# A change to a kernel

A Trainium2 kernel in Tile for eight cores. Each change is traced through the code before it is run; then its result is given, and at the end why.

## The inputs

From the reference program:

~~~python
kernel_name = 'mk_xattn_ffn_d1_seqx_r8_8a40aa'
~~~

The reference program's inputs, by name, type and shape, before any split over the cores:

~~~text
x: bfloat16 [4, 256, 128]
ctx_768: bfloat16 [4, 256, 96]
L0_xattn_q_w: bfloat16 [128, 128]
L0_xattn_q_b: bfloat16 [128]
L0_xattn_kv_w: bfloat16 [96, 256]
L0_xattn_kv_b: bfloat16 [256]
L0_xattn_proj_w: bfloat16 [128, 128]
L0_xattn_proj_b: bfloat16 [128]
L0_ffn_ln1_w: bfloat16 [128]
L0_ffn_ln2_w: bfloat16 [128]
L0_ffn_Wq: bfloat16 [128, 128]
L0_ffn_bq: bfloat16 [128]
L0_ffn_Wk: bfloat16 [128, 32]
L0_ffn_bk: bfloat16 [32]
L0_ffn_Wv: bfloat16 [128, 32]
L0_ffn_bv: bfloat16 [32]
L0_ffn_qn_w: bfloat16 [8]
L0_ffn_kn_w: bfloat16 [8]
L0_ffn_Wg: bfloat16 [8, 8]
L0_ffn_bg: bfloat16 [8]
L0_ffn_Wo: bfloat16 [128, 128]
L0_ffn_bo: bfloat16 [128]
L0_ffn_Wr: bfloat16 [128, 8]
L0_ffn_br: bfloat16 [8]
L0_ffn_W1: bfloat16 [8, 128, 512]
L0_ffn_b1: bfloat16 [8, 512]
L0_ffn_W2: bfloat16 [8, 256, 128]
L0_ffn_b2: bfloat16 [8, 128]
~~~

## The kernel

This version passes the check below.

~~~python
import numpy as np
import concourse.bass as bass
from concourse import mybir
F32 = mybir.dt.float32
BF = mybir.dt.bfloat16
HF = mybir.dt.float16
U32 = mybir.dt.uint32
I32 = mybir.dt.int32
AF = mybir.ActivationFunctionType
OP = mybir.AluOpType
AX = mybir.AxisListType
NEG = -1.0e30
QC, KC = 6.25, 8.0
SHIFT = 64.0
SC = 8.0 ** -0.5
def input_shard_spec():
    ab = ("core_a", "core_b")
    return {"x": (ab, None, None), "ctx_768": (ab, None, None)}
def _core_table():
    inv = 1.0 / 10000.0 ** (np.arange(0, 8, 2, dtype=np.float32) / 8)
    t = np.arange(256, dtype=np.float32)
    f = t[:, None] * inv[None, :].astype(np.float32)
    c, s = np.cos(f), np.sin(f)
    i = np.arange(128)
    tab = np.zeros((8, 128, 208), np.float32)
    for r in range(8):
        h = r % 2
        cc, ss = c[h::2], s[h::2]
        tab[r, :, 0:4] = cc
        tab[r, :, 4:8] = cc
        tab[r, :, 8:12] = -ss
        tab[r, :, 12:16] = ss
        own = np.where(i[:, None] <= i[None, :], 0.0, NEG)
        other = np.where(2 * i[:, None] + 1 - h <= 2 * i[None, :] + h, 0.0, NEG)
        tab[r, :, 16:144] = other
        tab[r, 0:64, 144:208] = own[0:64, 0:64]
        tab[r, 64:128, 144:208] = other[0:64, 0:64]
    return tab.reshape(8 * 128, 208)
def _small_pack():
    p = np.arange(128)
    jm = ((p[:, None] // 8) % 4 == np.arange(4)[None, :]).astype(np.float32)
    iota = np.tile(np.arange(1, 9, dtype=np.float32), (128, 1))
    return np.concatenate([jm, iota], axis=1)
def _big_pack():
    p = np.arange(128)
    causal = np.where(p[:, None] <= p[None, :], 0.0, NEG).astype(np.float32)
    block = (p[:, None] // 8 == p[None, :] // 8).astype(np.float32)
    e8 = np.zeros((128, 128), np.float32)
    e8[:8] = (np.arange(8)[:, None] == p[None, :] % 8)
    return np.concatenate([causal, block, e8], axis=1)
def kernel(tc, ins, outs):
    nc = tc.nc
    with tc.sbuf_pool(name="sb", bufs=1) as sb, tc.psum_pool(name="ps", bufs=1) as ps:
        with tc.manual_schedule():
            small_d = nc.inline_tensor(_small_pack(), name="csmall")
            big_d = nc.inline_tensor(_big_pack(), name="cbig")
            core_d = nc.inline_tensor(_core_table(), name="ctab")
            tiles = _load(nc, sb, ins, (small_d, big_d, core_d))
            bad = _build(tc, nc, sb, ps, ins, outs, tiles, False)
            flag = nc.values_load(bad[0:1, 0:1], min_val=0, max_val=1 << 20, skip_runtime_bounds_check_because="a count of at most 8 * 128 * 32 head rows")
            with tc.If(flag > 0, preferred_fallthrough_block=False):
                _build(tc, nc, sb, ps, ins, outs, tiles, True)
def _load(nc, sb, ins, tables):
    W = lambda k: ins["L0_xattn_" + k]
    G = lambda k: ins["L0_ffn_" + k]
    row = lambda ap: ap[:].unsqueeze(0)
    col = lambda ap: ap[:].unsqueeze(1)
    dve, act, pool = nc.vector, nc.scalar, nc.gpsimd
    small_d, big_d, core_d = tables
    def T(shape, dt, name):
        return sb.tile(shape, dt, name=name)
    sp = nc.sync.dma_start
    x2 = T([128, 2, 128], BF, "x2")
    sp(out=x2[:], in_=ins["x"][:, :, :].rearrange("b (p t) c -> p (b t) c", t=2))
    ctx_sb = T([128, 2, 96], BF, "ctx_sb")
    act.dma_start(out=ctx_sb[:], in_=ins["ctx_768"][:, :, :].rearrange("b (p k) c -> p (b k) c", k=2))
    act.preload_act_table_set("natural_log_exp_and_others")
    wkv = T([97, 256], BF, "wkv")
    sp(out=wkv[0:96, :], in_=W("kv_w")[:, :])
    cs = T([128, 12], F32, "cs")
    sp(out=cs[:], in_=small_d[:, :])
    wq = T([128, 128], BF, "wq")
    sp(out=wq[:], in_=W("q_w")[:, :])
    zz = T([128, 128], HF, "zz")
    dve.memset(zz[:], 0.0)
    rows = T([128, 384], BF, "rows")
    dve.memset(rows[:], 0.0)
    pidv = dve.partition_id()
    wp = T([128, 128], BF, "wp")
    sp(out=wp[:], in_=W("proj_w")[:, :])
    sp(out=rows[0:1, 0:128], in_=row(W("proj_b")))
    wqkv = T([128, 192], BF, "wqkv")
    sp(out=wqkv[:, 0:128], in_=G("Wq")[:, :])
    sp(out=wqkv[:, 128:160], in_=G("Wk")[:, :])
    sp(out=wqkv[:, 160:192], in_=G("Wv")[:, :])
    ln1c = T([128, 1], BF, "ln1c")
    sp(out=ln1c[:], in_=col(G("ln1_w")))
    qkn = T([128, 2, 8], BF, "qkn")
    sp(out=qkn[:, 0, :], in_=row(G("qn_w")).to_broadcast([128, 8]))
    sp(out=qkn[:, 1, :], in_=row(G("kn_w")).to_broadcast([128, 8]))
    core = T([128, 208], F32, "core")
    w1 = T([128, 8, 512], BF, "w1")
    w1v = G("W1")[:, :, :].rearrange("e d f -> d e f")
    w2 = T([128, 2, 8, 128], BF, "w2")
    sp(out=w1[:, 0:4, :], in_=w1v[:, 0:4, :])
    bB = T([128, 192], BF, "bB")
    sp(out=bB[:, 0:128], in_=row(G("bq")).to_broadcast([128, 128]))
    sp(out=bB[:, 128:160], in_=row(G("bk")).to_broadcast([128, 32]))
    sp(out=bB[:, 160:192], in_=row(G("bv")).to_broadcast([128, 32]))
    cb = T([128, 384], F32, "cb")
    sp(out=cb[:], in_=big_d[:, :])
    sp(out=w1[:, 4:8, :], in_=w1v[:, 4:8, :])
    wg = T([128, 9], BF, "wg")
    dve.memset(wg[:], 0.0)
    sp(out=wg[0:8, 0:8], in_=G("Wg")[:, :])
    sp(out=wg[0:8, 8:9], in_=col(G("bg")))
    wo = T([128, 128], BF, "wo")
    for b in range(2):
        sp(out=wo[64 * b:64 * b + 64, :], in_=G("Wo")[:, :].rearrange("(i b d) c -> b i d c", b=2, d=8)[b])
    sp(out=rows[0:1, 128:256], in_=row(G("bo")))
    ln2c = T([128, 1], BF, "ln2c")
    sp(out=ln2c[:], in_=col(G("ln2_w")))
    wr = T([128, 8], BF, "wr")
    sp(out=wr[:], in_=G("Wr")[:, :])
    brB = T([128, 8], BF, "brB")
    sp(out=brB[:], in_=row(G("br")).to_broadcast([128, 8]))
    b1 = T([128, 512], BF, "b1")
    dve.memset(b1[:], 0.0)
    sp(out=b1[0:8, :], in_=G("b1")[:, :])
    b2 = T([128, 128], BF, "b2")
    dve.memset(b2[:], 0.0)
    sp(out=b2[0:8, :], in_=G("b2")[:, :])
    idb = T([128, 128], BF, "idb")
    idw = T([128, 192], HF, "idw")
    idh = idw[:, 64:192]
    idf = T([128, 128], F32, "idf")
    oneh = T([128, 128], HF, "oneh")
    onef = T([128, 128], BF, "onef")
    pool.memset(onef[:], 1.0)
    pool.affine_select(idb[:], onef[:], pattern=[[-1, 128]], compare_op=OP.is_equal, fill=0.0, base=0, channel_multiplier=1)
    pool.dma_start(out=wkv[96:97, :], in_=row(W("kv_b")))
    pool.dma_start(out=rows[0:1, 256:384], in_=row(W("q_b")))
    ctxT = T([97, 256], BF, "ctxT")
    pool.memset(ctxT[96:97, :], 1.0)
    pool.tensor_copy(idh, idb[:])
    pool.memset(idw[:, 0:64], 0.0)
    oh = T([128, 128], HF, "oh")
    pool.memset(oh[:, 8:128], 0.0)
    half = T([128, 1], F32, "half")
    pool.memset(half[:], -0.5)
    pool.tensor_copy(idf[:], idb[:])
    vA = T([128, 2, 16, 9], HF, "vA")
    pool.memset(vA[:], 1.0)
    vB = T([128, 3, 4, 9], HF, "vB")
    pool.memset(vB[:], 1.0)
    kz = T([128, 2, 320], HF, "kz")
    pool.memset(kz[:].bitcast(F32), 0.0)
    qh = T([128, 152], HF, "qh")
    pool.memset(qh[:, 128:152], 0.0)
    pool.memset(oneh[:], 1.0)
    pid = pool.partition_id()
    pool.dma_start(out=core[:], in_=core_d[bass.ds(pid * 128, 128), :])
    x_sb = T([128, 128], BF, "x_sb")
    xo_pool = x2[:, bass.ds(pid & 1, 1), :].rearrange("p o c -> p (o c)")
    xo = x2[:, bass.ds(pidv & 1, 1), :].rearrange("p o c -> p (o c)")
    slot = bass.ds((pidv + 1 - (pidv & 1) * 2).with_bounds(min_val=0, max_val=7), 1)
    return (xo, xo_pool, slot, idw, x_sb, ctx_sb, wkv, cs, wq, rows, wp, wqkv, ln1c, qkn, core, w1, w2, bB, cb, wg, wo, ln2c, wr, brB,
            b1, b2, idb, idh, idf, oneh, onef, zz, ctxT, oh, half, vA, vB, kz, qh)
def _build(tc, nc, sb, ps, ins, outs, tiles, safe):
    out = outs[0]
    G = lambda k: ins["L0_ffn_" + k]
    mm, tr = nc.tensor.matmul, nc.tensor.transpose
    dve, act, pool = nc.vector, nc.scalar, nc.gpsimd
    def T(shape, dt, name):
        return sb.tile(shape, dt, name=name + ("_s" if safe else ""))
    def PS(shape, dt, name, tag):
        return ps.tile(shape, dt, name=name, tag=tag, bufs=1)
    def PSS(name):
        return ps.tile([128, 2, 512], F32, name=name, tag="S", bufs=2)
    (xo, xo_pool, slot, idw, x_sb, ctx_sb, wkv, cs, wq, rows, wp, wqkv, ln1c, qkn, core, w1, w2, bB, cb, wg, wo, ln2c, wr, brB, b1, b2,
     idb, idh, idf, oneh, onef, zz, ctxT, oh, half, vA, vB, kz, qh) = tiles
    ones4 = onef[:].unsqueeze(1).to_broadcast([128, 4, 128])
    one4 = ones4[0:1]
    def warm(ap, n, own=False, width=2):
        for _ in range(0 if safe else n):
            mm(ap, zz[:], ones4[:, 0:width, :], start=own, stop=own)
    jm = cs[:, 0:4]
    iota1 = cs[:, 4:12]
    def rsq(src, n, name, scale, eps):
        a = T([128, n], F32, name + "_a")
        act.activation(a[:], src, AF.Ln, scale=scale, bias=eps)
        r = T([128, n], F32, name + "_r")
        act.activation(r[:], a[:], AF.Exp, scale=-0.5)
        return r
    st0 = T([128, 6], F32, "st0")
    dve.bn_stats(st0[:], xo)
    mv0 = T([128, 2], F32, "mv0")
    dve.bn_aggr(mv0[:], st0[:])
    p_w = PSS("p_w0")
    warm(p_w[:, 0, :], 4, True, 4)
    warm(p_w[:, 0, :], 1, True, 4)
    p_ct = [PS([96, 128], BF, "p_ct0", "m0")[:], PSS("p_ct1")[0:96, 0, 0:64].bitcast(BF)]
    for k in range(2):
        tr(p_ct[k], ctx_sb[:, k, :], idb[:])
    warm(p_w[:, 0, 0:256], 2, True)
    r0 = rsq(mv0[:, 1:2], 1, "r0", 1.0, 1e-5)
    xl = T([128, 128], HF, "xl")
    dve.tensor_scalar(xl[:], xo, mv0[:, 0:1], r0[:], OP.subtract, OP.mult)
    act.copy(ctxT[0:96, 0:128], p_ct[0])
    dve.tensor_copy(ctxT[0:96, 128:256], p_ct[1])
    xc = T([128, 128], F32, "xc")
    pool.tensor_scalar(xc[:], xo_pool, mv0[:, 0:1], None, OP.subtract)
    pool.tensor_copy(x_sb[:], xo_pool)
    p_xT = PS([128, 128], HF, "p_xT", "m1")
    tr(p_xT[:], xl[:], idh)
    p_kA = [PS([128, 128], F32, f"p_kA{k}", f"o{k}") for k in range(2)]
    for k in range(2):
        mm(p_kA[k][:], wkv[:, 0:128], ctxT[:, k * 128:(k + 1) * 128], start=True, stop=True)
    p_q = PS([128, 128], F32, "p_q", "m0")
    mm(p_q[:], rows[:, 256:384], onef[:], start=True, stop=False)
    kM = T([128, 2, 4, 128], HF, "kM")
    def clamp(dst, src, c):
        if safe:
            dve.tensor_copy(dst, src)
        else:
            dve.tensor_scalar(dst, src, -c, c, OP.max, OP.min)
    xlT = T([128, 128], HF, "xlT")
    dve.tensor_copy(xlT[:], p_xT[:])
    kc = T([128, 128], HF, "kc")
    kc1 = T([128, 128], HF, "kc1")
    clamp(kc[:], p_kA[0][:], KC)
    for j in (1, 3):
        act.activation(kM[:, 0, j, :], kc[:], AF.Copy, scale=jm[:, j:j + 1])
    dve.tensor_scalar(kM[:, 0, 0, :], kc[:], jm[:, 0:1], None, OP.mult)
    mm(p_q[:], wq[:], xlT[:], start=False, stop=True)
    qT = T([128, 128], HF, "qT")
    clamp(qT[:], p_q[:], QC)
    dve.tensor_scalar(kM[:, 0, 2, :], kc[:], jm[:, 2:3], None, OP.mult)
    clamp(kc1[:], p_kA[1][:], KC)
    for j in range(4):
        dve.tensor_scalar(kM[:, 1, j, :], kc1[:], jm[:, j:j + 1], None, OP.mult)
    lim = T([128, 5], F32, "lim")
    if not safe:
        for k, t in enumerate((kc, kc1)):
            dve.tensor_reduce(lim[:, 3 + k:4 + k], t[:], AX.X, OP.max, apply_absolute_value=True)
    p_v = PS([128, 2, 128], F32, "p_v", "m1")
    for k in range(2):
        mm(p_v[:, k, :], ctxT[:, k * 128:(k + 1) * 128], wkv[:, 128:256], start=True, stop=True)
    warm(p_w[:, 0, 0:256], 1, True)
    seen = T([128, 4], BF, "seen")
    dve.tensor_copy(vA[:, :, :, 0:8], p_v[:].rearrange("p k (h d) -> p k h d", d=8))
    P1 = T([128, 2, 16, 128], BF, "P1")
    p_ow = [PS([128, 512], F32, f"p_o{a}", f"o{a}") for a in range(2)]
    p_o = [t[:, 0:72].rearrange("p (h d) -> p h d", d=9) for t in p_ow]
    rl = T([128, 16], F32, "rl")
    o1 = T([128, 16, 8], HF, "o1")
    def true_max(name, heads):
        nmx = T([128, 16], F32, name + "_n")
        for h in range(16):
            p_tok = PS([128, 2, 128], F32, f"{name}_t{h}", "o1")
            heads(h, p_tok)
            m2_ = T([128, 2], F32, f"{name}_m{h}")
            dve.tensor_reduce(m2_[:], p_tok[:], AX.X, OP.max)
            dve.tensor_tensor(nmx[:, h:h + 1], m2_[:, 0:1], m2_[:, 1:2], OP.max)
        dve.tensor_scalar(nmx[:], nmx[:], -1.0, None, OP.mult)
        p_mT = PS([16, 128], F32, name + "_p", "o1")
        mm(p_mT[:], nmx[:], idf[:], start=True, stop=True)
        mT = T([128, 128], F32, name + "_T")
        dve.memset(mT[:], 0.0)
        dve.tensor_copy(mT[0:16, :], p_mT[:])
        spread = T([128, 16, 128], F32, name + "_s")
        pool.affine_select(spread[:], mT[:].unsqueeze(1).to_broadcast([128, 16, 128]), pattern=[[-1, 16], [0, 128]], compare_op=OP.is_equal, fill=0.0, base=0, channel_multiplier=1)
        return spread
    if safe:
        onesf = T([128, 128], F32, "onesf")
        pool.memset(onesf[:], 1.0)
        def heads1(h, p_tok):
            sl = slice(32 * (h // 4), 32 * (h // 4) + 32)
            mm(p_tok[:], qT[sl, :], kM[sl, :, h % 4, :], start=True, stop=True)
        max1 = true_max("max1", heads1)
    def s1(k, gp):
        p_s = PSS(f"s{gp}{k}")
        for j in range(4):
            for gg in range(2):
                g = 2 * gp + gg
                sl = slice(32 * g, 32 * g + 32)
                mm(p_s[:, gg, j * 128:(j + 1) * 128], kM[sl, k, j, :], qT[sl, :], start=True, stop=not safe)
        for gg in range(2 if safe else 0):
            g = 2 * gp + gg
            mm(p_s[:, gg, :].rearrange("p (j n) -> p j n", j=4), onesf[:], max1[:, 4 * g:4 * g + 4, :], start=False, stop=True)
        act.activation(P1[:, k, 8 * gp:8 * gp + 8, :].rearrange("p h n -> p (h n)"), p_s[:].rearrange("p a f -> p (a f)"), AF.Exp, scale=SC, bias=0.0 if safe else -SHIFT)
    def pv(po, P, V, k, gp):
        for h in range(8):
            mm(po[gp][:, h, :], P[:, k, 8 * gp + h, :], V(k, 8 * gp + h), start=False, stop=(k == 1 and h == 7))
    def norm_heads(po, r, o, gp):
        a = 8 * gp
        dve.reciprocal(r[:, a:a + 8], po[gp][:, :, 8])
        dve.tensor_tensor(o[:, a:a + 8, :], po[gp][:, :, 0:8], r[:, a:a + 8].unsqueeze(2).to_broadcast([128, 8, 8]), OP.mult)
    def opened(w):
        mm(w[:, 0:256], zz[:], ones4[:, 0:2, :], start=True, stop=False)
    v1 = lambda k, h: vA[:, k, h, :]
    s1(0, 0)
    s1(0, 1)
    opened(p_ow[1])
    w1a = p_ow[1][:, 0:256]
    warm(w1a, 2)
    p_x1 = PS([128, 128], F32, "p_x1", "m0")
    mm(p_x1[:], idf[:], xc[:], start=True, stop=False)
    s1(1, 0)
    p_x1T = PS([128, 128], F32, "p_x1T", "m1")
    mm(p_x1T[:], xc[:], idf[:], start=True, stop=False)
    wps = T([128, 1], F32, "wps")
    wpm = T([128, 1], F32, "wpm")
    wpc = T([128, 128], HF, "wpc")
    pbs = T([128, 1], F32, "pbs")
    pbm = T([128, 1], F32, "pbm")
    pbc = T([128, 128], HF, "pbc")
    for w_, s_, m_, c_ in ((rows[:, 0:128], pbs, pbm, pbc), (wp[:], wps, wpm, wpc)):
        dve.tensor_reduce(s_[:], w_, AX.X, OP.add)
        dve.tensor_scalar(m_[:], s_[:], 1.0 / 128, None, OP.mult)
        dve.tensor_scalar(c_[:], w_, m_[:], None, OP.subtract)
    okk = T([128, 3], F32, "okk")
    fit2 = T([128, 1], F32, "fit2")
    if safe:
        dve.memset(fit2[:], 1.0)
    else:
        for a, t in enumerate((qT[:], qkn[:, 0, :], qkn[:, 1, :])):
            dve.tensor_reduce(lim[:, a:a + 1], t, AX.X, OP.max, apply_absolute_value=True)
        dve.tensor_tensor(okk[:, 2:3], lim[:, 1:2], lim[:, 2:3], OP.mult)
        dve.tensor_scalar(fit2[:], okk[:, 2:3], 80.0 / (8.0 * SC), None, OP.is_lt)
    dve.tensor_copy(seen[:, 0:2], bB[:, 127:129])
    dve.tensor_copy(seen[:, 2:3], bB[:, 160:161])
    opened(p_ow[0])
    pv(p_o, P1, v1, 0, 0)
    s1(1, 1)
    warm(w1a, 1)
    pv(p_o, P1, v1, 0, 1)
    warm(w1a, 1)
    mm(p_x1[:], oneh[:], pbc[:], start=False, stop=False)
    mm(p_x1T[:], pbc[:], oneh[:], start=False, stop=False)
    pv(p_o, P1, v1, 1, 0)
    norm_heads(p_o, rl, o1, 0)
    warm(w1a, 2)
    pv(p_o, P1, v1, 1, 1)
    p_w = PSS("p_w1")
    w1b = p_w[:, 0, 0:256]
    warm(w1b, 3, True)
    ln1f = T([128, 1], F32, "ln1f")
    pool.tensor_copy(ln1f[:], ln1c[:])
    wl = T([128, 192], HF, "wl")
    pool.tensor_scalar(wl[:], wqkv[:], ln1f[:], None, OP.mult)
    cidx = T([128, 8, 128], HF, "cidx")
    pool.tensor_tensor(cidx[:], idh.unsqueeze(1).to_broadcast([128, 8, 128]), iota1.unsqueeze(2).to_broadcast([128, 8, 128]), OP.mult)
    qkf = T([128, 2, 8], F32, "qkf")
    pool.tensor_scalar(qkf[:, 0, :], qkn[:, 0, :], SC, fit2[:], OP.mult, OP.mult)
    pool.tensor_copy(qkf[:, 1, :], qkn[:, 1, :])
    rope = T([128, 2, 20, 8], HF, "rope")
    for t in range(2):
        tb = core[:, 8 * t:8 * t + 8].unsqueeze(1)
        pool.tensor_tensor(rope[:, t, 0:16, :], tb.to_broadcast([128, 16, 8]), qkf[:, 0:1, :].to_broadcast([128, 16, 8]), OP.mult)
        pool.tensor_tensor(rope[:, t, 16:20, :], tb.to_broadcast([128, 4, 8]), qkf[:, 1:2, :].to_broadcast([128, 4, 8]), OP.mult)
    caus = T([128, 128], BF, "caus")
    pool.tensor_copy(caus[:], cb[:, 0:128])
    cor2 = T([128, 192], BF, "cor2")
    pool.tensor_copy(cor2[:], core[:, 16:208])
    blk = cb[:, 128:256]
    e8 = T([128, 128], BF, "e8")
    pool.tensor_copy(e8[:], cb[:, 256:384])
    norm_heads(p_o, rl, o1, 1)
    p_oT = PS([128, 128], HF, "p_oT", "o0")
    tr(p_oT[:], o1[:].rearrange("p h d -> p (h d)"), idh)
    warm(w1b, 2, True)
    oT = T([128, 128], HF, "oT")
    dve.tensor_copy(oT[:], p_oT[:])
    mm(p_x1[:], oT[:], wpc[:], start=False, stop=True)
    mm(p_x1T[:], wpc[:], oT[:], start=False, stop=True)
    warm(w1b, 3, True)
    junk = T([128, 128], F32, "junk")
    var = T([128, 1], F32, "var")
    act.activation(junk[:], p_x1[:], AF.Square, scale=128.0 ** -0.5, accum_out=var[:])
    x1T = T([128, 128], HF, "x1T")
    dve.tensor_copy(x1T[:], p_x1T[:])
    r2 = rsq(var[:], 1, "r2", 1.0 + 1e-6, 1e-11)
    r1 = rsq(var[:], 1, "r1", 1.0, 1e-5)
    p_qkv = PS([128, 192], F32, "p_qkv", "o1")
    mm(p_qkv[:], x1T[:], wl[:], start=True, stop=True)
    masks = (caus[:, 64:128], cor2[:, 64:128], cor2[:, 128:192])
    def masked(t):
        p_s = PSS(f"t{t}")
        for a in range(2):
            mm(p_s[:, a, :].rearrange("p (j n) -> p j n", j=8), idb[:], masks[t].unsqueeze(1).to_broadcast([128, 8, 64]), start=True, stop=False)
        return p_s
    p_t0, p_t2 = masked(0), masked(2)
    warm(p_t2[:, 1, 0:256], 9)
    qs = T([128, 160], HF, "qs")
    dve.scalar_tensor_tensor(qs[:], p_qkv[:, 0:160], r2[:], bB[:, 0:160], OP.mult, OP.add)
    sq = T([128, 160], BF, "sq")
    dve.tensor_tensor(sq[:], qs[:], qs[:], OP.mult)
    ssq = T([128, 20], F32, "ssq")
    dve.tensor_reduce(ssq[:], sq[:].rearrange("p (h d) -> p h d", d=8), AX.X, OP.add)
    rn = rsq(ssq[:], 20, "rn", 0.125, 1e-6)
    zc = T([128, 129], F32, "zc")
    z = zc[:, 0:128]
    pool.memset(zc[:, 128:129], (128.0 * 1e-6) ** 0.5)
    act.activation(z, p_x1[:], AF.Copy, scale=r1[:])
    m1 = T([128, 20, 8], HF, "m1")
    m2 = T([128, 20, 8], HF, "m2")
    m3 = T([128, 20, 8], HF, "m3")
    qsv = qs[:].rearrange("p (h d) -> p h d", d=8)
    dve.tensor_tensor(m1[:], qsv, rope[:, 0], OP.mult)
    dve.tensor_tensor(m2[:, :, 0:4], qsv[:, :, 4:8], rope[:, 1, :, 0:4], OP.mult)
    dve.tensor_tensor(m2[:, :, 4:8], qsv[:, :, 0:4], rope[:, 1, :, 4:8], OP.mult)
    send = T([128, 64], HF, "send")
    dve.scalar_tensor_tensor(send[:, 32:64], p_qkv[:, 160:192], r2[:], bB[:, 160:192], OP.mult, OP.add)
    dve.tensor_tensor(m3[:], m1[:], m2[:], OP.add)
    rnk = rn[:, 16:20].unsqueeze(2).to_broadcast([128, 4, 8])
    dve.tensor_tensor(send[:, 0:32].rearrange("p (g d) -> p g d", d=8), m3[:, 16:20], rnk, OP.mult)
    kzv = [kz[:, b, :].rearrange("p (e x) -> p e x", e=2)[:, :, 0:128].rearrange("p e (a y) -> p e a y", a=2)[:, :, :, 0:8] for b in range(2)]
    dve.tensor_tensor(kzv[0], m3[:, 16:20].rearrange("p (a e) d -> p e a d", e=2), rn[:, 16:20].rearrange("p (a e) -> p e a", e=2).unsqueeze(3).to_broadcast([128, 2, 2, 8]), OP.mult)
    dve.tensor_tensor(qh[:, 0:128].rearrange("p (h d) -> p h d", d=8), m3[:, 0:16], rn[:, 0:16].unsqueeze(2).to_broadcast([128, 16, 8]), OP.mult)
    every = T([128, 8, 64], HF, "every")
    with tc.collective(replica_groups=[list(range(8))], shared_outs=[every[:]], sems=1) as cc:
        (recv,) = cc.sems
        inc = cc.remote_dma_broadcast_einops(every[:], send[:], remote_sem=recv, repeat="R p f -> S p R f")
        cc.wait_inc(recv, inc, acquire=[every[:]])
    for k in range(0 if safe else 2):
        pool.memset(w2[0:1, k, 0, 0:1], 0.0)
        nc.sync.dma_start(out=w2[:, k, :, :], in_=G("W2")[:, k * 128:(k + 1) * 128, :].rearrange("e f d -> f e d"))
    sv = send[:, 32:64].rearrange("p (g d) -> p g d", d=8)
    pool.tensor_copy(vB[:, 0, :, 0:8], sv)
    pool.tensor_copy(vB[0:64, 2, :, 0:8], sv[0:64])
    q4T = T([128, 4, 128], HF, "q4T")
    p_kT = PS([128, 2, 128], HF, "p_kT", "o0")
    for e in range(2):
        tr(p_kT[:, e, :], kz[:, 0, 128 * e:128 * e + 128], idh)
    p_q4 = [PS([128, 2, 128], HF, f"p_q4{a}", ("m1", "o1")[a]) for a in range(2)]
    for a in range(2):
        for b in range(2):
            j = 2 * a + b
            tr(p_q4[a][:, b, :], qh[:, 8 * j:8 * j + 128], idh)
    p_x2w = PS([128, 512], F32, "p_x2", "m0")
    p_x2 = p_x2w[:, 0:128]
    w2a = p_x2w[:, 0:256]
    opened(p_x2w)
    warm(w2a, 2)
    kT2 = T([128, 2, 3, 128], HF, "kT2")
    dve.tensor_copy(kT2[:, :, 0, :], p_kT[:])
    dve.tensor_copy(q4T[:, 0:2, 64:128], p_q4[0][:, :, 64:128])
    act.copy(q4T[:, 2:4, 64:128], p_q4[1][:, :, 64:128])
    pool.tensor_copy(kT2[:, :, 2, 0:64], kT2[:, :, 0, 0:64])
    iotaE = T([128, 8, 128], HF, "iotaE")
    wof = T([128, 128], BF, "wof")
    pool.tensor_scalar(wof[:], wo[:], 0.5, None, OP.mult)
    ln2f = T([128, 1], F32, "ln2f")
    pool.tensor_copy(ln2f[:], ln2c[:])
    wrf = T([128, 8], F32, "wrf")
    pool.tensor_scalar(wrf[:], wr[:], ln2f[:], None, OP.mult)
    pool.tensor_copy(iotaE[:], iota1.unsqueeze(2).to_broadcast([128, 8, 128]))
    for a in range(2):
        dve.tensor_copy(q4T[:, 2 * a:2 * a + 2, 0:64], p_q4[a][:, :, 0:64])
    def s2(t, p_s):
        lo = 0 if t == 2 else 64
        for e in range(2):
            for a in range(2):
                sl = slice(64 * a, 64 * a + 64)
                mm(p_s[:, a, 256 * e:256 * e + 256], kT2[sl, e, t, :], q4T[sl, :, lo:lo + 64], start=False, stop=(e == 1 and not safe))
        if safe:
            for a in range(2):
                mm(p_s[:, a, :].rearrange("p (j n) -> p j n", j=8), onesf[:], max2[:, 8 * a:8 * a + 8, lo:lo + 64], start=False, stop=True)
    P2 = T([128, 3, 16, 64], BF, "P2")
    def e2(t, p_s, heads):
        a, n = heads.start // 8, (heads.stop - heads.start) // 8
        act.activation(P2[:, t, heads, :], p_s[:, a:a + n, :].rearrange("p a (h n) -> p (a h) n", n=64), AF.Exp)
    if not safe:
        s2(0, p_t0)
        e2(0, p_t0, slice(0, 16))
    dve.tensor_copy(kzv[1].unsqueeze(1), every[:, slot, 0:32].rearrange("p o (a e d) -> p o e a d", a=2, e=2))
    dve.tensor_copy(vB[:, 1, :, 0:8], every[:, slot, 32:64].rearrange("p o (g d) -> p (o g) d", d=8))
    wgb = T([128, 16, 8], HF, "wgb")
    bgh = T([128, 1], F32, "bgh")
    p_kR = PS([128, 2, 128], HF, "p_kR", "o0")
    for e in range(2):
        tr(p_kR[:, e, :], kz[:, 1, 128 * e:128 * e + 128], idh)
    p_v3 = PS([128, 41], F32, "p_v3", "o1")
    p_wg = p_v3[:, 32:41]
    mm(p_v3[:, 0:32], idw[:, 0:128], vB[:, 1, :, 0:8], start=True, stop=True)
    mm(p_wg, e8[:], wg[:], start=True, stop=True)
    mm(p_x2w[:, 0:129], idf[:], zc[:], start=False, stop=False)
    dve.tensor_copy(kT2[:, :, 2, 64:128], p_kR[:, :, 0:64])
    dve.tensor_copy(kT2[:, :, 1, :], p_kR[:])
    dve.tensor_copy(vB[64:128, 2, :, 0:8], p_v3[64:128, 0:32].rearrange("p (g d) -> p g d", d=8))
    dve.tensor_tensor(wgb[:], blk.rearrange("p (h d) -> p h d", d=8), p_v3[:, 32:40].unsqueeze(1).to_broadcast([128, 16, 8]), OP.mult)
    dve.tensor_scalar(bgh[:], p_v3[:, 40:41], 0.5, None, OP.mult)
    if not safe:
        rr = T([128, 2, 16], F32, "rr")
        ok = T([128, 2, 16], F32, "ok")
        dve.tensor_scalar(rr[:, 0, :], rl[:], 1.0e-36, 1.0e31, OP.max, OP.min)
        dve.tensor_tensor(ok[:, 0, :], rr[:, 0, :], rl[:], OP.is_equal)
        dve.tensor_reduce(okk[:, 2:3], ok[:, 0, :], AX.X, OP.min)
        dve.tensor_tensor(lim[:, 3:4], lim[:, 3:4], lim[:, 4:5], OP.max)
        dve.tensor_scalar(okk[:, 0:1], lim[:, 0:1], QC, fit2[:], OP.is_lt, OP.mult)
        dve.tensor_scalar(okk[:, 1:2], lim[:, 3:4], KC, okk[:, 2:3], OP.is_lt, OP.mult)
        dve.tensor_tensor(okk[:, 0:1], okk[:, 0:1], okk[:, 1:2], OP.mult)
    if not safe:
        dve.tensor_scalar(b1[:, 0:256], b1[:, 0:256], 0.5, None, OP.mult)
        for a in range(2):
            dve.tensor_scalar(w1[:, 4 * a:4 * a + 4, 0:256], w1[:, 4 * a:4 * a + 4, 0:256], 0.5, None, OP.mult)
    if safe:
        p_mk = PS([128, 2, 128], F32, "p_mk", "o1")
        mm(p_mk[:, 0, :], caus[:], idb[:], start=True, stop=True)
        mm(p_mk[:, 1, :], cor2[:, 0:128], idb[:], start=True, stop=True)
        maskT = T([128, 2, 128], BF, "maskT")
        dve.tensor_copy(maskT[:], p_mk[:])
        def heads2(h, p_tok):
            sl = slice(32 * (h // 4), 32 * (h // 4) + 8)
            mm(p_tok[:], idb[:], maskT[:], start=True, stop=False)
            mm(p_tok[:], q4T[sl, h % 4, :], kT2[sl, h // 4 % 2, 0:2, :], start=False, stop=True)
        max2 = true_max("max2", heads2)
        s2(0, p_t0)
        e2(0, p_t0, slice(0, 16))
    rl2 = T([128, 16], F32, "rl2")
    o2 = T([128, 2, 8, 8], HF, "o2")
    p_o2w = [PS([128, 72], F32, f"p_o2{a}", f"o{a}") for a in range(2)]
    def pv2(t, gp):
        x = 36 * (t != 2)
        for i in range(4):
            pair = 4 * gp + i
            mm(p_o2w[gp][:, x + 9 * i:x + 9 * i + 9], P2[:, t, 2 * pair:2 * pair + 2, :].rearrange("p b n -> p (b n)"), vB[:, t, pair // 2, :], start=False, stop=(t == 1 and i == 3))
    def norm2(gp):
        o = p_o2w[gp][:].rearrange("p (x i d) -> p x i d", x=2, d=9)
        r = rl2[:, 8 * gp:8 * gp + 8].rearrange("p (x i) -> p x i", x=2)
        dve.reciprocal(r, o[:, :, :, 8])
        dve.tensor_tensor(o2[:, :, 4 * gp:4 * gp + 4, :], o[:, :, :, 0:8], r.unsqueeze(3).to_broadcast([128, 2, 4, 8]), OP.mult)
    s2(2, p_t2)
    e2(2, p_t2, slice(0, 16))
    p_t1 = masked(1)
    s2(1, p_t1)
    for gp in range(2):
        e2(1, p_t1, slice(8 * gp, 8 * gp + 8))
    for a in range(2):
        mm(p_o2w[a][:], zz[:], ones4[:, 0, 0:72], start=True, stop=False)
    p_x2T = PS([128, 128], F32, "p_x2T", "m1")
    mm(p_x2T[:], z, idf[:], start=True, stop=False)
    mm(p_x2, onef[:], rows[:, 128:256], start=False, stop=False)
    mm(p_x2T[:], rows[:, 128:256], onef[:], start=False, stop=False)
    pv2(0, 0)
    pv2(0, 1)
    pv2(2, 0)
    pv2(2, 1)
    pv2(1, 0)
    norm2(0)
    pv2(1, 1)
    warm(w2a, 4)
    tw = T([128, 1], F32, "tw")
    act.activation(tw[:], P2[:, 1, 15, 63:64], AF.Tanh)
    norm2(1)
    p_oT2 = PS([128, 128], HF, "p_oT2", "o0")
    for x in range(2):
        for b in range(2):
            sl = slice(64 * b, 64 * b + 64)
            tr(p_oT2[sl, 64 * x:64 * x + 64], o2[sl, x, :, :].rearrange("p i d -> p (i d)"), idh[sl, sl])
    warm(w2a, 2)
    oT2 = T([128, 128], HF, "oT2")
    dve.tensor_copy(oT2[:], p_oT2[:])
    if not safe:
        okc = T([128, 1], HF, "okc")
        dve.tensor_scalar(rr[:, 1, :], rl2[:], 1.0e-30, 1.0e20, OP.max, OP.min)
        dve.tensor_tensor(ok[:, 1, :], rr[:, 1, :], rl2[:], OP.is_equal)
        dve.tensor_reduce(okk[:, 2:3], ok[:, 1, :], AX.X, OP.min)
        dve.tensor_tensor(okc[:], okk[:, 0:1], okk[:, 2:3], OP.mult)
        oks = T([1, 1], F32, "oks")
    p_g = PSS("p_g")[:, 0, 0:128]
    mm(p_g, wgb[:].rearrange("p h d -> p (h d)"), oT2[:], start=True, stop=True)
    p_yw = PS([128, 512], F32, "p_y", "o1")
    p_y = p_yw[:, 0:128]
    opened(p_yw)
    w2b = p_yw[:, 0:256]
    mm(p_y, idb[:], x_sb[:], start=False, stop=False)
    mm(p_y, oT[:], wp[:], start=False, stop=False)
    warm(w2b, 2)
    th = T([128, 128], F32, "th")
    act.activation(th[:], p_g, AF.Tanh, scale=0.5, bias=bgh[:])
    og = T([128, 128], HF, "og")
    dve.scalar_tensor_tensor(og[:], th[:], 1.0, oT2[:], OP.add, OP.mult)
    mm(p_x2, og[:], wof[:], start=False, stop=True)
    mm(p_x2T[:], wof[:], og[:], start=False, stop=True)
    if not safe:
        p_ok = PSS("p_ok")[0:1, 0, 0:1]
        mm(p_ok, okc[:], oneh[:, 0:1], start=True, stop=True)
    warm(w2b, 3)
    ms = T([128, 1], F32, "ms")
    junk2 = T([128, 129], F32, "junk2")
    act.activation(junk2[:], p_x2w[:, 0:129], AF.Square, scale=128.0 ** -0.5, accum_out=ms[:])
    x2T = T([128, 128], F32, "x2T")
    dve.tensor_copy(x2T[:], p_x2T[:])
    r3 = T([128, 1], F32, "r3")
    pool.tensor_tensor(r3[:], ms[:], half[:], OP.pow)
    if not safe:
        dve.tensor_copy(oks[:], p_ok)
        oka = T([1, 8, 1], F32, "oka")
        with tc.collective(replica_groups=[list(range(8))], shared_outs=[oka[:]], sems=1) as cc:
            (recv,) = cc.sems
            inc = cc.remote_dma_broadcast_einops(oka[:], oks[:], remote_sem=recv, repeat="R p f -> S p R f")
            cc.wait_inc(recv, inc, acquire=[oka[:]])
        bad = T([1, 1], I32, "bad")
        oksum = T([1, 1], F32, "oksum")
    p_lg = PS([128, 8], F32, "p_lg", "o0")
    mm(p_lg[:], x2T[:], wrf[:], start=True, stop=True)
    mm(p_y, idf[:], z, start=False, stop=False)
    mm(p_y, og[:], wof[:], start=False, stop=False)
    mm(p_y, onef[:], rows[:, 0:128], start=False, stop=False)
    mm(p_y, onef[:], rows[:, 128:256], start=False, stop=False)
    warm(w2b, 5)
    lg = T([128, 8], F32, "lg")
    dve.scalar_tensor_tensor(lg[:], p_lg[:], r3[:], brB[:], OP.mult, OP.add)
    h2 = T([128, 128], HF, "h2")
    act.activation(h2[:], p_x2, AF.Copy, scale=r3[:])
    mx = T([128, 8], F32, "mx")
    dve.max(mx[:], lg[:])
    ix = T([128, 8], U32, "ix")
    dve.max_index(ix[:], mx[:], lg[:])
    ix1 = T([128, 1], F32, "ix1")
    dve.tensor_scalar(ix1[:], ix[:, 0:1], 1.0, None, OP.add)
    D = T([128, 8, 128], HF, "D")
    for a, b in ((0, 2), (2, 4), (4, 8)):
        dve.tensor_scalar(D[:, a:b, :], cidx[:, a:b, :], ix1[:], None, OP.is_equal)
    dg = T([128, 128], HF, "dg")
    act.activation(dg[:], idh, AF.Copy, scale=ix1[:])
    dve.tensor_scalar(oh[:, 0:8], iota1, ix1[:], None, OP.is_equal)
    hm = T([128, 8, 128], HF, "hm")
    p_hS = PSS("p_hS")
    p_h = [PS([128, 256], F32, "p_h0", "m0")[:], PS([128, 256], F32, "p_h1", "m1")[:], p_hS[:, 0, 0:256], PS([128, 256], F32, "p_h3", "o0")[:]]
    p_bt = PSS("p_bt")
    p_ot, p_b = p_bt[:, 1, 0:128], p_bt[:, 0, 0:128]
    for i in range(4):
        mm(p_h[i], h2[:], D[:, 2 * i:2 * i + 2, :], start=True, stop=True)
    mm(p_b, oneh[:], dg[:], start=True, stop=True)
    mm(p_ot, oh[:], idh, start=True, stop=True)
    for i in range(4):
        dst = hm[:, 2 * i:2 * i + 2, :].rearrange("p e n -> p (e n)")
        if i % 2 == 0:
            act.activation(dst, p_h[i], AF.Copy, scale=ln2f[:])
        else:
            dve.tensor_scalar(dst, p_h[i], ln2f[:], None, OP.mult)
    pb = T([128, 128], HF, "pb")
    act.copy(pb[:], p_b)
    ohT = T([128, 128], BF, "ohT")
    act.copy(ohT[:], p_ot)
    am = T([128, 2, 8, 128], HF, "am")
    mB = T([128, 8, 128], HF, "mB")
    t2 = T([128, 2, 128], F32, "t2")
    ac = T([128, 2, 128], HF, "ac")
    def up(k, c, p_u, experts):
        f0 = 256 * c + 128 * k
        for e in experts:
            mm(p_u, w1[:, e, f0:f0 + 128], hm[:, e, :], start=(e == 0), stop=False)
        if experts[-1] == 7:
            mm(p_u, b1[:, f0:f0 + 128], ohT[:], start=False, stop=True)
    def gate(k, p_u):
        act.activation(t2[:, k, :], p_u, AF.Tanh, scale=0.5)
    def glu(k, p_u):
        dve.scalar_tensor_tensor(ac[:, k, :], t2[:, k, :], 1.0, p_u, OP.add, OP.mult)
    def mask(k):
        parts = ((dve, 0, 4), (dve, 4, 8)) if k == 0 else ((dve, 0, 4), (pool, 6, 8), (dve, 4, 6))
        for eng, a, b in parts:
            eng.tensor_tensor(am[:, k, a:b, :], mB[:, a:b, :], ac[:, k:k + 1, :].to_broadcast([128, b - a, 128]), OP.mult)
    p_u01 = PS([128, 128], F32, "p_u01", "m0")
    p_u00 = PS([128, 128], F32, "p_u00", "m1")
    for c, experts in ((1, (0, 1)), (0, (0, 1)), (1, (2, 3)), (0, (2, 3)), (1, (4, 5, 6, 7)), (0, (4, 5, 6, 7))):
        up(0, c, (p_u00, p_u01)[c][:], experts)
        if experts[-1] == 7 and c == 1:
            gate(0, p_u01[:])
    dve.tensor_tensor(mB[:], iotaE[:], pb[:].unsqueeze(1).to_broadcast([128, 8, 128]), OP.is_equal)
    glu(0, p_u00[:])
    mask(0)
    p_u11 = PS([128, 128], F32, "p_u11", "o0")
    p_u10 = PS([128, 128], F32, "p_u10", "m0")
    up(1, 1, p_u11[:], range(8))
    gate(1, p_u11[:])
    up(1, 0, p_u10[:], range(8))
    mm(p_y, ohT[:], b2[:], start=False, stop=False)
    glu(1, p_u10[:])
    mask(1)
    if not safe:
        dve.tensor_reduce(oksum[:], oka[:].rearrange("p r f -> p (r f)"), AX.X, OP.add)
        dve.tensor_scalar(bad[:], oksum[:], -1.0, 1024.0, OP.mult, OP.add)
    for k in range(2):
        for e in (range(8) if k == 0 else (0, 1, 2, 3, 6, 7, 4, 5)):
            mm(p_y, am[:, k, e, :], w2[:, k, e, :], start=False, stop=(k == 1 and e == 5))
    res = T([128, 128], BF, "res")
    dve.tensor_copy(res[:], p_y)
    fin = T([128, 8, 128], BF, "fin")
    with tc.collective(replica_groups=[list(range(8))], shared_outs=[fin[:]], sems=1) as cc:
        (recv,) = cc.sems
        inc = cc.remote_dma_broadcast_einops(fin[:], res[:], remote_sem=recv, repeat="R p f -> S p R f")
        cc.wait_inc(recv, inc, acquire=[fin[:]])
    nc.sync.dma_start(out=out[:, :, :].rearrange("b (p h) c -> p b (h c)", h=2), in_=fin[:].rearrange("p (b h) c -> p b (h c)", h=2))
    return None if safe else bad
~~~

## The check

Each version is built for the chip and then run in the instruction-level simulator with its race detector on. The run must end, and the outputs must be finite and agree with the reference within bounds. A version can fail by a data race, a semaphore race, a deadlock, NaN or inf, wrong values, a read of memory that it has not written, or a refusal by the build. The simulator fills memory that was never written with NaN and refuses most reads of bytes that still belong to an earlier tile. Tile gives a tile its slot at its first write; tiles of one tag take their slots in the order in which the code first writes them, while other ready work may be reordered; a deadlock over slots is found when the kernel is built. The race detector takes semaphore waits and drains, with what follows from them, as order. Queue order serves between TensorE's matmuls and transposes, except in the row-tile case below; on another engine it does not order a compute instruction's write after an earlier compute instruction's read, whatever the distance. It also counts as data races, when nothing orders them, two engines on one PSUM bank and 32-partition quadrant, reads included; two matmuls from different row tiles of one tiling mode into one bank and quadrant; and two Pool instructions in which different Q7 cores both read or both write the same 16 partitions, the cores being counted from each operand's start partition. A wait on an engine's compute instruction covers its earlier compute instructions. Most reads of SBUF or PSUM bytes last written under another tensor's name are refused, padding included.

## Change 1, to the kernel above

~~~diff
--- before.py
+++ after.py
@@ -288,7 +288,10 @@
         for gg in range(2 if safe else 0):
             g = 2 * gp + gg
             mm(p_s[:, gg, :].rearrange("p (j n) -> p j n", j=4), onesf[:], max1[:, 4 * g:4 * g + 4, :], start=False, stop=True)
-        act.activation(P1[:, k, 8 * gp:8 * gp + 8, :].rearrange("p h n -> p (h n)"), p_s[:].rearrange("p a f -> p (a f)"), AF.Exp, scale=SC, bias=0.0 if safe else -SHIFT)
+        n = 1 if k and gp else 2
+        for a in range(0, 2, n):
+            h = 8 * gp + 4 * a
+            act.activation(P1[:, k, h:h + 4 * n, :].rearrange("p h n -> p (h n)"), p_s[:, a:a + n, :].rearrange("p a f -> p (a f)"), AF.Exp, scale=SC, bias=0.0 if safe else -SHIFT)
     def pv(po, P, V, k, gp):
         for h in range(8):
             mm(po[gp][:, h, :], P[:, k, 8 * gp + h, :], V(k, 8 * gp + h), start=False, stop=(k == 1 and h == 7))
@@ -394,31 +397,35 @@
     warm(p_t2[:, 1, 0:256], 9)
     qs = T([128, 160], HF, "qs")
     dve.scalar_tensor_tensor(qs[:], p_qkv[:, 0:160], r2[:], bB[:, 0:160], OP.mult, OP.add)
+    send = T([128, 72], HF, "send")
+    dve.scalar_tensor_tensor(send[:, 32:64], p_qkv[:, 160:192], r2[:], bB[:, 160:192], OP.mult, OP.add)
     sq = T([128, 160], BF, "sq")
     dve.tensor_tensor(sq[:], qs[:], qs[:], OP.mult)
+    m1 = T([128, 20, 8], HF, "m1")
+    m2 = T([128, 20, 8], HF, "m2")
+    m3 = T([128, 16, 8], HF, "m3")
+    qsv = qs[:].rearrange("p (h d) -> p h d", d=8)
+    dve.tensor_tensor(m1[:], qsv, rope[:, 0], OP.mult)
     ssq = T([128, 20], F32, "ssq")
     dve.tensor_reduce(ssq[:], sq[:].rearrange("p (h d) -> p h d", d=8), AX.X, OP.add)
-    rn = rsq(ssq[:], 20, "rn", 0.125, 1e-6)
+    rn_a = T([128, 20], F32, "rn_a")
+    rn = T([128, 20], F32, "rn")
+    act.activation(rn_a[:], ssq[:], AF.Ln, scale=0.125, bias=1e-6)
+    act.activation(rn[:], rn_a[:], AF.Exp, scale=-0.5)
+    act.activation(send[:, 64:72].bitcast(F32), rn_a[:, 16:20], AF.Exp, scale=-0.5)
     zc = T([128, 129], F32, "zc")
     z = zc[:, 0:128]
     pool.memset(zc[:, 128:129], (128.0 * 1e-6) ** 0.5)
     act.activation(z, p_x1[:], AF.Copy, scale=r1[:])
-    m1 = T([128, 20, 8], HF, "m1")
-    m2 = T([128, 20, 8], HF, "m2")
-    m3 = T([128, 20, 8], HF, "m3")
-    qsv = qs[:].rearrange("p (h d) -> p h d", d=8)
-    dve.tensor_tensor(m1[:], qsv, rope[:, 0], OP.mult)
     dve.tensor_tensor(m2[:, :, 0:4], qsv[:, :, 4:8], rope[:, 1, :, 0:4], OP.mult)
     dve.tensor_tensor(m2[:, :, 4:8], qsv[:, :, 0:4], rope[:, 1, :, 4:8], OP.mult)
-    send = T([128, 64], HF, "send")
-    dve.scalar_tensor_tensor(send[:, 32:64], p_qkv[:, 160:192], r2[:], bB[:, 160:192], OP.mult, OP.add)
-    dve.tensor_tensor(m3[:], m1[:], m2[:], OP.add)
-    rnk = rn[:, 16:20].unsqueeze(2).to_broadcast([128, 4, 8])
-    dve.tensor_tensor(send[:, 0:32].rearrange("p (g d) -> p g d", d=8), m3[:, 16:20], rnk, OP.mult)
+    sk = send[:, 0:32].rearrange("p (g d) -> p g d", d=8)
+    dve.tensor_tensor(sk, m1[:, 16:20], m2[:, 16:20], OP.add)
+    dve.tensor_tensor(m3[:], m1[:, 0:16], m2[:, 0:16], OP.add)
     kzv = [kz[:, b, :].rearrange("p (e x) -> p e x", e=2)[:, :, 0:128].rearrange("p e (a y) -> p e a y", a=2)[:, :, :, 0:8] for b in range(2)]
-    dve.tensor_tensor(kzv[0], m3[:, 16:20].rearrange("p (a e) d -> p e a d", e=2), rn[:, 16:20].rearrange("p (a e) -> p e a", e=2).unsqueeze(3).to_broadcast([128, 2, 2, 8]), OP.mult)
-    dve.tensor_tensor(qh[:, 0:128].rearrange("p (h d) -> p h d", d=8), m3[:, 0:16], rn[:, 0:16].unsqueeze(2).to_broadcast([128, 16, 8]), OP.mult)
-    every = T([128, 8, 64], HF, "every")
+    dve.tensor_tensor(kzv[0], sk.rearrange("p (a e) d -> p e a d", e=2), rn[:, 16:20].rearrange("p (a e) -> p e a", e=2).unsqueeze(3).to_broadcast([128, 2, 2, 8]), OP.mult)
+    dve.tensor_tensor(qh[:, 0:128].rearrange("p (h d) -> p h d", d=8), m3[:], rn[:, 0:16].unsqueeze(2).to_broadcast([128, 16, 8]), OP.mult)
+    every = T([128, 8, 72], HF, "every")
     with tc.collective(replica_groups=[list(range(8))], shared_outs=[every[:]], sems=1) as cc:
         (recv,) = cc.sems
         inc = cc.remote_dma_broadcast_einops(every[:], send[:], remote_sem=recv, repeat="R p f -> S p R f")
@@ -446,7 +453,7 @@
     kT2 = T([128, 2, 3, 128], HF, "kT2")
     dve.tensor_copy(kT2[:, :, 0, :], p_kT[:])
     dve.tensor_copy(q4T[:, 0:2, 64:128], p_q4[0][:, :, 64:128])
-    act.copy(q4T[:, 2:4, 64:128], p_q4[1][:, :, 64:128])
+    dve.tensor_copy(q4T[:, 2:4, 64:128], p_q4[1][:, :, 64:128])
     pool.tensor_copy(kT2[:, :, 2, 0:64], kT2[:, :, 0, 0:64])
     iotaE = T([128, 8, 128], HF, "iotaE")
     wof = T([128, 128], BF, "wof")
@@ -474,7 +481,9 @@
     if not safe:
         s2(0, p_t0)
         e2(0, p_t0, slice(0, 16))
-    dve.tensor_copy(kzv[1].unsqueeze(1), every[:, slot, 0:32].rearrange("p o (a e d) -> p o e a d", a=2, e=2))
+    every32 = every[:].rearrange("p r c -> p (r c)").bitcast(F32).rearrange("p (r c) -> p r c", r=8)
+    rno = every32[:, slot, 32:36].rearrange("p o (a e) -> p o e a", e=2).unsqueeze(4).to_broadcast([128, 1, 2, 2, 8])
+    dve.tensor_tensor(kzv[1].unsqueeze(1), every[:, slot, 0:32].rearrange("p o (a e d) -> p o e a d", a=2, e=2), rno, OP.mult)
     dve.tensor_copy(vB[:, 1, :, 0:8], every[:, slot, 32:64].rearrange("p o (g d) -> p (o g) d", d=8))
     wgb = T([128, 16, 8], HF, "wgb")
     bgh = T([128, 1], F32, "bgh")
~~~

### Trace

1. The diff in order.
- `s1`: the Exp is split by `n = 1 if k and gp else 2`; it touches `P1` and both banks of `p_s` (tag S).
- `send` becomes [128,72] HF; its V write and `m1` move up; `m3` shrinks to 16 heads.
- `rsq` for `rn` is written out, with a third ACT instruction into `send[:, 64:72].bitcast(F32)`.
- K goes into `send[:, 0:32]` without its norm; `kzv[0]` reads `sk`; `every` becomes [128,8,72].
- The `q4T[:, 2:4, 64:128]` copy moves from ACT to DVE; it reads tag o1.
- `kzv[1]` becomes a product of `every` and an fp32 view `rno`.

2. `s1` by hand. (k,gp)=(0,0): n=2, a=0, h=0, heads 0:8, both banks. (0,1): n=2, h=8, heads 8:16. (1,0): `k and gp` is 0, so n=2 and h=0. (1,1): n=1; a=0 gives h=8, heads 8:12, bank 0; a=1 gives h=12, heads 12:16, bank 1. Each one-bank step is 4*128=512 columns on both sides. Coverage is complete.

3. Could ACT read a bank while PE writes it? All eight score matmuls, and the safe pass's two max matmuls, precede both Exps. Tile tracks these reads of `p_s`. `pv(p_o, P1, v1, 1, 1)` reads heads 8 to 15 and depends on both pieces. The next S tile's first write has to follow both readers. No cycle arises, because no PE instruction stands between the pieces. This suspicion closes.

4. Who fills `send`? Columns 32:64 come from the moved `scalar_tensor_tensor`, which uses `r2` and `p_qkv`, both ready for `qs` just above. Columns 0:32 come from `tensor_tensor(sk, m1[:, 16:20], m2[:, 16:20], OP.add)`. Columns 64:72 are 8 halves, or 16 bytes: four fp32 values from `rn_a[:, 16:20]`. The start byte is 128, a multiple of 4 as operand alignment requires. All 72 columns are written before `remote_dma_broadcast_einops` reads them. The writers are DVE and ACT on disjoint bytes, and the bitcast stays inside the same tile.

5. `m1` needs `qs` and `rope[:, 0]`; both are written earlier, and the cross-engine wait on Pool comes from the tile dependency. `m2[:, :, 0:4]` and `4:8` still cover 20 heads before `sk` and `m3`. `m3[:]` is [128,16,8], which fits `qh`'s view and the 16-head `rn[:, 0:16]` broadcast.

6. Does the local K change value? Before, `m3[:, 16:20]` was the sum rounded to HF and then multiplied by fp32 `rn`. Now `sk` is that same sum in HF, and `kzv[0]` multiplies by the same `rn`. The result is identical. `rn` holds 20 fp32 values with scale 0.125 and bias 1e-6, as `rsq` did. Ln and Exp are in the preloaded set, so no set switch appears.

7. Peer's K. `every` has rows of 72 halves, or 144 bytes, so the flattened width is 576 halves, or 288 fp32, split by r=8 into 36 each. Row 0 has its norms at fp32 32:36, which are bytes 128:144, equal to halves 64:72. Row 3 starts at byte 432, with norms at fp32 108+32=140, byte 560, equal to half 280 = 3*72+64. Row 7 starts at fp32 252, with norms at 284:288, the last bytes. The index stays inside the tile for `slot` 0 to 7.

8. Layout of `rno`: [128,1,4] becomes "p o e a" with g = 2a+e, then broadcasts to [128,1,2,2,8]. The K view has the same order "p o e a d", and `kzv[1].unsqueeze(1)` has [128,1,2,2,8]. Group g multiplies norm g. The peer formerly sent round(m3*rn); the receiver now computes round(m3*rn) from the same fp32 bits. The values agree.

9. Is this operand legal on DVE? The Trainium skill's scalar-operands page names `s3s3d3_tt`, three 3-D patterns. The free dims here are 1,2,2,8, where the leading one has size 1 and the three real ones match `kzv[0]`'s operation. The old copy carried the same unit dimension, but through another instruction. Does the builder drop a unit dimension with a register offset? The printed lines do not show it. A unit dimension steps nowhere, so the access needs only three real dimensions. A small build risk stays. Both inputs are in SBUF and start at partition 0, so the different-quadrant hang clause is not met.

10. Could the transfer trip on NaN? The fp32 norms travel as HF. A low half such as 0x7E01 would be a NaN if looked at as fp16. The broadcast moves bytes between equal dtypes, HF to HF, and performs no arithmetic. Later HF reads of `every` take only 0:32 and 32:64; 64:72 is read only as fp32. The pattern reaches no computation as a half. A finiteness test on the transfer itself is not visible in the code.

11. Semaphores: the collective keeps one `recv`, its `inc` is returned by the call for the new size, and `acquire=[every[:]]` covers all 1152 bytes per partition, norms included. The `every32` view is over that same tile, so its read follows the wait.

12. `q4T` copy: `p_q4[1]` is HF in tag o1, and DVE now reads all of it, in the 64:128 piece and the 0:64 piece. The next o1 tile is `p_v3`, written by PE after those reads. DVE may read PSUM; ACT no longer touches that bank here, so no pair of reading engines meets. `s2(0, ...)` waits on DVE for all of its q columns.

13. Safe pass: names get `_s`, including `send`, `every`, `rn_a` and `rn`. `kz`, `qh` and `vB` are shared as before, and every value that `_build` writes there is rewritten in order. The normal pass's readers are tracked. The tiles themselves grow by 16 bytes in `send` and 128 in `every`, less 64 in `m3`, per pass, which is small.

14. Forecast: no ordering or value fault was found. The riskiest new access is `every32[:, slot, 32:36]`, closed by the 36-word row arithmetic of step 7 and by `cc.wait_inc(recv, inc, acquire=[every[:]])`. What remains is the unit dimension of step 9 and the half-word patterns of step 10, neither of which the printed lines turn into a failure. The version is expected to pass.

Verdict before the run: it passes the check (chance of passing: 71 in 100).

### Result

The version produced NaN or inf.

~~~text
concourse.bass_interp.WorkerFailure: Worker process crashed during simulation: 1 (exit code 1), 4 (exit code 1), 5 (exit code 1), 6 (exit code 1), 7 (exit code 1), 8 (exit code 1)
Worker 1 raised bass_rust.NonfiniteError: send_439 has 5 nan elements, 0.054253472222222224%
(The other workers' errors are in this exception's `raised`, and on stderr.)
~~~

## Trying a fix

Step 10 meets this fault and dismisses it. In the message, 5 of `send_439`'s 128*72 = 9216 halves are NaN (0.05425%): likely norm words from columns 64:72 read as HF. A repair can carry them under their own dtype; declaring `send` and `every` F32 keeps every bit.

~~~diff
--- before.py
+++ after.py
@@ -398,6 +398,7 @@
     qs = T([128, 160], HF, "qs")
     dve.scalar_tensor_tensor(qs[:], p_qkv[:, 0:160], r2[:], bB[:, 0:160], OP.mult, OP.add)
-    send = T([128, 72], HF, "send")
-    dve.scalar_tensor_tensor(send[:, 32:64], p_qkv[:, 160:192], r2[:], bB[:, 160:192], OP.mult, OP.add)
+    send = T([128, 36], F32, "send")
+    sendh = send[:].bitcast(HF)
+    dve.scalar_tensor_tensor(sendh[:, 32:64], p_qkv[:, 160:192], r2[:], bB[:, 160:192], OP.mult, OP.add)
     sq = T([128, 160], BF, "sq")
     dve.tensor_tensor(sq[:], qs[:], qs[:], OP.mult)
@@ -413,5 +414,5 @@
     act.activation(rn_a[:], ssq[:], AF.Ln, scale=0.125, bias=1e-6)
     act.activation(rn[:], rn_a[:], AF.Exp, scale=-0.5)
-    act.activation(send[:, 64:72].bitcast(F32), rn_a[:, 16:20], AF.Exp, scale=-0.5)
+    act.activation(send[:, 32:36], rn_a[:, 16:20], AF.Exp, scale=-0.5)
     zc = T([128, 129], F32, "zc")
     z = zc[:, 0:128]
@@ -420,5 +421,5 @@
     dve.tensor_tensor(m2[:, :, 0:4], qsv[:, :, 4:8], rope[:, 1, :, 0:4], OP.mult)
     dve.tensor_tensor(m2[:, :, 4:8], qsv[:, :, 0:4], rope[:, 1, :, 4:8], OP.mult)
-    sk = send[:, 0:32].rearrange("p (g d) -> p g d", d=8)
+    sk = sendh[:, 0:32].rearrange("p (g d) -> p g d", d=8)
     dve.tensor_tensor(sk, m1[:, 16:20], m2[:, 16:20], OP.add)
     dve.tensor_tensor(m3[:], m1[:, 0:16], m2[:, 0:16], OP.add)
@@ -426,5 +427,5 @@
     dve.tensor_tensor(kzv[0], sk.rearrange("p (a e) d -> p e a d", e=2), rn[:, 16:20].rearrange("p (a e) -> p e a", e=2).unsqueeze(3).to_broadcast([128, 2, 2, 8]), OP.mult)
     dve.tensor_tensor(qh[:, 0:128].rearrange("p (h d) -> p h d", d=8), m3[:], rn[:, 0:16].unsqueeze(2).to_broadcast([128, 16, 8]), OP.mult)
-    every = T([128, 8, 72], HF, "every")
+    every = T([128, 8, 36], F32, "every")
     with tc.collective(replica_groups=[list(range(8))], shared_outs=[every[:]], sems=1) as cc:
         (recv,) = cc.sems
@@ -434,5 +435,5 @@
         pool.memset(w2[0:1, k, 0, 0:1], 0.0)
         nc.sync.dma_start(out=w2[:, k, :, :], in_=G("W2")[:, k * 128:(k + 1) * 128, :].rearrange("e f d -> f e d"))
-    sv = send[:, 32:64].rearrange("p (g d) -> p g d", d=8)
+    sv = sendh[:, 32:64].rearrange("p (g d) -> p g d", d=8)
     pool.tensor_copy(vB[:, 0, :, 0:8], sv)
     pool.tensor_copy(vB[0:64, 2, :, 0:8], sv[0:64])
@@ -482,8 +483,8 @@
         s2(0, p_t0)
         e2(0, p_t0, slice(0, 16))
-    every32 = every[:].rearrange("p r c -> p (r c)").bitcast(F32).rearrange("p (r c) -> p r c", r=8)
-    rno = every32[:, slot, 32:36].rearrange("p o (a e) -> p o e a", e=2).unsqueeze(4).to_broadcast([128, 1, 2, 2, 8])
-    dve.tensor_tensor(kzv[1].unsqueeze(1), every[:, slot, 0:32].rearrange("p o (a e d) -> p o e a d", a=2, e=2), rno, OP.mult)
-    dve.tensor_copy(vB[:, 1, :, 0:8], every[:, slot, 32:64].rearrange("p o (g d) -> p (o g) d", d=8))
+    everyh = every[:].rearrange("p r c -> p (r c)").bitcast(HF).rearrange("p (r c) -> p r c", r=8)
+    rno = every[:, slot, 32:36].rearrange("p o (a e) -> p o e a", e=2).unsqueeze(4).to_broadcast([128, 1, 2, 2, 8])
+    dve.tensor_tensor(kzv[1].unsqueeze(1), everyh[:, slot, 0:32].rearrange("p o (a e d) -> p o e a d", a=2, e=2), rno, OP.mult)
+    dve.tensor_copy(vB[:, 1, :, 0:8], everyh[:, slot, 32:64].rearrange("p o (g d) -> p (o g) d", d=8))
     wgb = T([128, 16, 8], HF, "wgb")
     bgh = T([128, 1], F32, "bgh")
~~~

The norms now travel as the fp32 values they are. Two finite halves cannot form an fp32 NaN or inf: an all-ones fp32 exponent needs an all-ones fp16 exponent in the upper half. K and V are still read as halves by DVE and Pool. Sizes stay 144 and 1152 bytes per partition. The remaining risk is a hidden fault behind the collective, such as the peer product's unit dimension; it weighs little. Chance of passing: 85 in 100.

The patched version passed the check.

The pass confirms that typing the payload F32 removes the NaN report. The patched version was not run on a chip. The same 144 bytes per core travel in each partition, and the product with `rno` is unchanged, so the patch quiets the check rather than altering what the program does. It gives up no part of the change. K and V are still read as halves in the patched version, so the NaN halves were norm words, as the try took for likely.

## Why change 1 failed

The deciding rule follows from the message: it counts NaN among the 9216 halves of `send`, an intermediate tile, and the only operand that reads columns 64:72 as HF is the broadcast's source. Before the change `send` held only computed fp16 values, and the passing run shows that they were finite.

On a chip the failing version is harmless here and only the checker objects: the transfer is HF to HF, the Trainium skill's DMA page has the default operation as memcpy, and the norms are read back only as fp32.

The trace in hindsight. Step 10 asked the right question, with 0x7E01 as its example, and closed it with "The pattern reaches no computation as a half" and "A finiteness test on the transfer itself is not visible in the code". That assumed that NaN matters only when arithmetic consumes it. The check lists NaN or inf as a failure of its own beside wrong values, and the broadcast's source operand `send[:]` is an HF read of all 72 columns. The odds were within reach: 128 * 4 = 512 low halves per core, and about 1 in 32 arbitrary patterns has the fp16 exponent bits full, so a clean run over eight cores was improbable. Step 14 then listed the same half-word patterns as a mere remainder.

Step 9 left a build risk over the unit dimension. The patched version keeps the same `rno` form and `kzv[1].unsqueeze(1)`, and it builds and passes. The offsets of step 7 and the byte counts of step 13 recount correctly.

To carry over. When fp32 values are packed into a half-precision tile for a transfer, check how every operand, the transfer's source included, reads those bytes: the simulator tests finiteness in the operand's dtype. Finite halves inside an fp32 tile are safe from that test, while finite fp32 words that an operand reads as fp16 are not.
